# A change to a kernel

A Trainium2 kernel in raw Bass. Each change is traced through the code before it is run; then its result is given, and at the end why.

## The inputs

From the reference program:

~~~python
kernel_name = 'mk_lm_tower_d1_tok_ids1024_r4_347945'
~~~

The reference program's inputs, by name, type and shape:

~~~text
x: int32 [64, 256]
L0_tok_embed_table: float32 [32768, 256]
L0_attn_Wf: float32 [256, 256]
L0_attn_Wi: float32 [256, 256]
L0_attn_Wh: float32 [256, 256]
L0_ffn_fast_b: float32 [16, 16]
L0_ffn_w_fc: float32 [1024, 256]
L0_ffn_w_proj: float32 [256, 1024]
L0_ffn_u: float32 [1024, 16]
L0_ffn_v: float32 [16, 256]
L0_ffn_gate: float32 []
~~~

## The kernel

This version passes the check below. Parts that the changes do not touch are left out, as marked.

~~~python
from contextlib import ExitStack
import concourse.bass as bass
from concourse import mybir
ALU = mybir.AluOpType
ACT = mybir.ActivationFunctionType
AX = mybir.AxisListType.X
F32 = mybir.dt.float32
F16 = mybir.dt.float16
BF16 = mybir.dt.bfloat16
I32 = mybir.dt.int32
P = 128
SEQS, T = 64, 256
D = 256
V = 32768
HID = 1024
R = 16
CHUNK = 512
N = SEQS * T // CHUNK
TILES = CHUNK // P
KD = D // P
FC = HID // P
EPS = 1e-5
FMAX = 3.4028234663852886e38
# ... lines 24 to 27 left out
FIRST_LOOP, LAST_LOOP = 3, N - 4
def build(nc, ids, table, wf, wi, wh, fast_b, w_fc, w_proj, u, v, gate, out):
    ctx = ExitStack()
    with ctx:
        def sb(name, shape, dt=F32):
            return ctx.enter_context(nc.sbuf_tensor(name, shape, dt))
        def sem(name):
            return ctx.enter_context(nc.semaphore(name))
        ident = sb("ident", [P, P])
        w_hi = sb("w_hi", [P, KD, 6, P], F16)
        w_lo = sb("w_lo", [P, KD, 6, P], F16)
        w_back = sb("w_back", [P, 6])
        fc_t = sb("fc_t", [P, KD, HID], BF16)
        low_a = sb("low_a", [P, KD, P], F16)
        low_u = sb("low_u", [P, HID], F16)
        relu_scale = sb("relu_scale", [P, FC])
        proj_t = sb("proj_t", [P, FC, D], BF16)
        proj_scale = sb("proj_scale", [P, D])
        minus_half = sb("minus_half", [P, TILES])
# ... lines 47 to 54 stand in the diff
        moments = [sb(f"moments{k}", [P, TILES, 2]) for k in range(2)]
# ... lines 56 to 63 stand in the diff
        cand_lin = sb("cand_lin", [P, KD, CHUNK])
        cand = sb("cand", [P, KD, CHUNK])
        value = sb("value", [P, KD, CHUNK])
        hid = sb("hid", [P, KD, CHUNK])
        low = sb("low", [P, CHUNK], F16)
        relu = sb("relu", [P, 2, 2, CHUNK])
        sq = sb("sq", [P, 2, 2, CHUNK])
        sq_hi = sb("sq_hi", [P, FC, CHUNK], F16)
        sq_lo = sb("sq_lo", [P, FC, CHUNK], F16)
        y_sb = sb("y_sb", [P, TILES, D])
        out_sb = sb("out_sb", [P, 2, TILES, D])
        ids_sb = sb("ids_sb", [P, P], I32)
        ids_f = sb("ids_f", [P, 4, P])
        w_raw = sb("w_raw", [P, 6, D])
# ... lines 78 to 80 left out
        fc_raw = sb("fc_raw", [P, FC, D])
        fc_a = sb("fc_a", [P, FC, D])
        fc_b = sb("fc_b", [P, FC, D], BF16)
# ... lines 84 to 93 left out
        u_hi = sb("u_hi", [P, FC, R], F16)
# ... lines 95 to 107 left out
        v_sb = sb("v_sb", [R, D])
        fb_sb = sb("fb_sb", [R, R])
        fb_t = sb("fb_t", [R, R])
        a_sb = sb("a_sb", [R, D])
        a_sq = sb("a_sq", [R, D])
        a_ss = sb("a_ss", [R, 1])
        a_norm = sb("a_norm", [R, 1])
        a_pow = sb("a_pow", [R, 1], I32)
        a_inv = sb("a_inv", [R, 1])
        a_nb = sb("a_nb", [R, P])
        plus_half = sb("plus_half", [R, 1])
        ones = sb("ones", [P, P])
        a_hi = sb("a_hi", [P, KD, R], F16)
        turned = ctx.enter_context(nc.psum_tensor("turned", [P, 1024], F32))
        y_ps = ctx.enter_context(nc.psum_tensor("y_ps", [P, TILES, D], F32))
# ... lines 123 to 129 stand in the diff
        ids_in, w_in, fc_in, pj_in, low_in = (sem(x) for x in ("ids_in", "w_in", "fc_in", "pj_in", "low_in"))
        blank_ready, ident_ready, consts_ready = sem("blank_ready"), sem("ident_ready"), sem("consts_ready")
        dve_chain = sem("dve_chain")
        ids_turned, idx_ready, ids_masked = sem("ids_turned"), sem("idx_ready"), sem("ids_masked")
        w_scaled, w_turned, w_hi_ready, w_lo_ready = (sem(x) for x in ("w_scaled", "w_turned", "w_hi_ready", "w_lo_ready"))
        fb_turned, fb_ready, a_ready, a_copied, a_summed, a_rooted, a_scaled, a_turned, low_a_ready = (sem(x) for x in (
            "fb_turned", "fb_ready", "a_ready", "a_copied", "a_summed", "a_rooted", "a_scaled", "a_turned", "low_a_ready"))
        anorm_spread, bound_set, bound_spread, u_ready, u_turned, u_copied = (sem(x) for x in (
            "anorm_spread", "bound_set", "bound_spread", "u_ready", "u_turned", "u_copied"))
        abs_summed, u_scaled, diag_ready, scales_set = (sem(x) for x in (
# ... lines 140 to 159 stand in the diff
        value_ready = sem("value_ready")
        scanned = sem("scanned")
        hid_turned = sem("hid_turned")
        h1_ready = sem("h1_ready")
        low_done = sem("low_done")
        low_hi_ready = sem("low_hi_ready")
        low_ready = sem("low_ready")
        fc_done = sem("fc_done")
        relu_ready = sem("relu_ready")
        sq_ready = sem("sq_ready")
        sq_hi_ready = sem("sq_hi_ready")
        sq_lo_ready = sem("sq_lo_ready")
# ... lines 172 to 175 left out
        def wait(eng, s, count):
            if not isinstance(count, int) or count > 0:
                eng.wait_ge(s, count)
        def pass_on(eng, passed, n):
            if not isinstance(n, int):
                eng.sem_inc(passed, 1)
        def steps(eng, step):
            for n in range(FIRST_LOOP):
                step(n, n // 2, n % 2)
            with eng.Fori(0, (LAST_LOOP + 1 - FIRST_LOOP) // 2) as i:
                step(i * 2 + FIRST_LOOP, i + FIRST_LOOP // 2, FIRST_LOOP % 2)
                step(i * 2 + FIRST_LOOP + 1, i + (FIRST_LOOP + 1) // 2, (FIRST_LOOP + 1) % 2)
            for n in range(LAST_LOOP + 1, N + 1):
# ... lines 189 to 194 stand in the diff
            sp.dma_start(ids_sb[:, :], ids.rearrange("b (h p) -> (b h) p", p=P)).then_inc(ids_in, 16)
            for g, w in enumerate((wf, wi, wh)):
                sp.dma_start(w_raw[:, 2 * g:2 * g + 2, :], w.rearrange("(h p) d -> p h d", p=P)).then_inc(w_in, 16)
            sp.dma_start(v_sb[:, :], v[:, :]).then_inc(low_in, 16)
            sp.dma_start(fb_sb[:, :], fast_b[:, :]).then_inc(low_in, 16)
            sp.dma_start(gate_sb[:, :], gate.partition_broadcast(P)).then_inc(low_in, 16)
# ... lines 201 to 207 stand in the diff
                first = sp.snap(m * CHUNK) if not isinstance(m, int) else m * CHUNK
                sp.wait_ge(out_ready, m + 1)
                sp.dma_start(out[bass.ds(first, CHUNK), :].rearrange("(j p) d -> p j d", p=P),
                             out_sb[:, even, :, :]).then_inc(stored[even], 16)
            steps(sp, step)
            for s in stored:
                sp.wait_ge(s, 16 * (N // 2))
        @block.gpsimd
        def _(pool):
            pool.memset(ident[:, :], 0.0).then_inc(blank_ready, 1)
            pool.memset(minus_half[:, :], -0.5).then_inc(consts_ready, 1)
            pool.memset(plus_half[:, :], 0.5).then_inc(consts_ready, 1)
            pool.memset(ones[:, :], 1.0).then_inc(consts_ready, 1)
            pool.wait_ge(blank_ready, 1)
# ... lines 222 to 228 stand in the diff
                pool.tensor_copy(idx_now[:, par, :], idx_all[:, bass.ds(c * TILES, TILES)]).then_inc(idx_set, 1)
                pool.wait_ge(raw_cleared, c + 1)
                pool.wait_ge(idx_set, c + 1)
                pass_on(pool, pool_passed, c)
                for j in range(TILES):
                    pool.indirect_dma_start(
                        rows_raw[:, par, j, :], None, table,
                        bass.IndirectOffsetOnAxis(ap=idx_now[:, par, j:j + 1], axis=0),
                        bounds_check=V - 1, oob_is_err=False).then_inc(gathered[par], 16)
            def root(k, c):
                pool.wait_ge(moments_ready[k], TILES * (c + 1))
                pass_on(pool, pool_passed, c)
                pool.tensor_scalar(var_eps[k][:, :], moments[k][:, :, 1], EPS, None, ALU.add)\
# ... lines 242 to 254 left out
            def step(n, h, par):
                m = n - 1
                first = isinstance(n, int) and n == 1
                if known_below(n, N - 1) and not first:
                    root(0, n + 1)
                if isinstance(n, int) and n == 0:
# ... lines 261 to 264 left out
                if known_below(n, N):
                    for e in range(KD):
                        pool.wait_ge(cand_ready, 2 * n + e + 1)
                        wait(pool, scanned, 4 * (n - 1) + 2 * e + 2)
# ... lines 269 to 271 left out
                if isinstance(n, int) and n == 0:
                    root(1, n)
                    pool.wait_ge(u_scaled, 1)
                    pool.tensor_tensor(u_diag[:, :, :], ident[:, :].unsqueeze(1).to_broadcast([P, FC, P]),
                                       u_inv[:, :].unsqueeze(2).to_broadcast([P, FC, P]), ALU.mult)\
                        .then_inc(diag_ready, 1)
                if first:
                    root(0, n + 1)
                if known_below(n, N - 3) and not (isinstance(n, int) and n == 0):
                    clear(n + 3, 1 - par)
                    gather(n + 3, 1 - par)
                if not isinstance(n, int) or 0 < n < N:
                    root(1, n)
                if not isinstance(n, int) or n > 0:
                    wait(pool, stored[1 - par], (h if par else h - 1) * 16)
                    pool.wait_ge(h1_ready, m + 1)
                    pool.wait_ge(y_scaled, m + 1)
                    pool.tensor_tensor(out_sb[:, 1 - par, :, :], y_sb[:, :, :], h1[:, 1 - par, :, :], ALU.add)\
                        .then_inc(out_ready, 1)
            steps(pool, step)
        @block.scalar
        def _(act):
            act.wait_ge(fc_in, 16)
            for g in range(FC):
                act.activation(fc_a[:, g, :], fc_raw[:, g, :], ACT.Abs, accum_out=fc_s[:, 0, g:g + 1])\
                    .then_inc(abs_summed, 1)
            for b in range(3):
                act.wait_ge(w_turned, b + 1)
                act.activation(w_hi[:, :, :, :].rearrange("p k g e -> p (k g e)")[:, b * 512:(b + 1) * 512],
                               bank[b][:, :], ACT.Copy).then_inc(w_hi_ready, 1)
            act.wait_ge(pj_in, 16)
            for k in range(KD):
# ... lines 304 to 311 stand in the diff
                wait(act, fc_done, FC * m)
                act.activation(low[:, :], bank[0][:, :], ACT.Copy).then_inc(low_hi_ready, 1)
            def copy_fc(b):
                k, g = divmod(4 * b, FC)
                act.wait_ge(fc_turned, b + 1)
                act.activation(fc_t[:, k, g * P:(g + 4) * P], fc_area[b], ACT.Copy).then_inc(fc_copied, 1)
            def copy_proj(b):
                act.wait_ge(pj_turned, b + 1)
                act.activation(proj_t[:, 2 * b:2 * b + 2, :], y_ps[:, 2 * (b % 2):2 * (b % 2) + 2, :], ACT.Copy)\
                    .then_inc(pj_copied, 1)
            def step(n, h, par):
# ... lines 323 to 333 stand in the diff
                                (forget, ACT.Sigmoid, 0.0), (inp, ACT.Sigmoid, 0.0),
                                (cand_sig, ACT.Sigmoid, 0.0), (cand_lin, ACT.Identity, 0.5))):
                            g = min(q, 2)
                            act.wait_ge(gate_done, 6 * n + 3 * e + g + 1)
                            if q == 0:
                                wait(act, scanned, 4 * (n - 1) + 2 * e + 2)
                            if q == 1:
                                wait(act, value_ready, 2 * (n - 1) + e + 1)
                            if q >= 2:
# ... lines 343 to 350 stand in the diff
                            if isinstance(n, int) and (n, e, q) == (0, 0, 1):
                                act.wait_ge(a_ready, 1)
# ... lines 353 to 359 stand in the diff
                                    copy_fc(b)
                elif back:
                    low_high(m)
                if isinstance(n, int) and n == 1:
                    for b in range(2, 4):
                        copy_fc(b)
                    for b in range(2):
                        act.wait_ge(u_turned, b + 1)
                        act.activation(low_u[:, b * 512:(b + 1) * 512], y_half[b], ACT.Copy)\
                            .then_inc(u_copied, 1)
                for p in range(FC // 2):
                    if back:
                        for f in (2 * p, 2 * p + 1):
                            act.wait_ge(fc_done, FC * m + f + 1)
                            wait(act, sq_ready, 4 * m + p - 1)
                            act.activation(relu[:, p % 2, f % 2, :], bank[fc_bank[f]][:, :], ACT.Relu,
                                           scale=relu_scale[:, f:f + 1]).then_inc(relu_ready, 1)
                        act.wait_ge(relu_ready, FC * m + 2 * p + 2)
# ... lines 378 to 389 stand in the diff
            pe.wait_ge(ident_ready, 1)
            pe.wait_ge(ids_masked, 1)
            pe.transpose(y_ps[:, 0, 0:P], ids_f[:, 3, :], ident[:, :]).then_inc(ids_turned, 1)
            pe.wait_ge(w_scaled, 1)
            for b in range(3):
                for q in range(4):
                    k, g = divmod(4 * b + q, 6)
                    ins = pe.transpose(bank[b][:, q * P:(q + 1) * P], w_raw[:, g, k * P:(k + 1) * P], ident[:, :])
                ins.then_inc(w_turned, 1)
            def low_rank_product(p):
                if p == 0:
                    pe.wait_ge(low_in, 64)
                    pe.transpose(y_ps[0:R, 2, 32:32 + R], fb_sb[:, :], ident[0:R, 0:R]).then_inc(fb_turned, 1)
                if p == 1:
                    pe.wait_ge(fb_ready, 1)
                    pe.matmul(y_ps[0:R, 1, :], fb_t[:, :], v_sb[:, :], start=True, stop=True).then_inc(a_ready, 1)
                if p == 5:
                    pe.wait_ge(a_scaled, 2)
                    for k in range(KD):
                        pe.transpose(y_ps[:, 2, 64 + k * R:64 + (k + 1) * R], a_sb[:, k * P:(k + 1) * P],
# ... lines 410 to 423 stand in the diff
            def spread_proj_scale():
                pe.wait_ge(scales_set, KD)
                for k in range(KD):
                    ins = pe.matmul(y_ps[:, 3, k * P:(k + 1) * P], pj_b[:, k, :], ident[:, :], start=True, stop=True)
                ins.then_inc(pj_spread, 1)
            def turn_fc(b):
                if b >= 2:
                    pe.wait_ge(fc_copied, b - 1)
                for q in range(4):
                    k, g = divmod(4 * b + q, FC)
                    ins = pe.matmul(fc_area[b][:, q * P:(q + 1) * P], fc_b[:, g, k * P:(k + 1) * P], u_diag[:, g, :],
                                    start=True, stop=True)
                ins.then_inc(fc_turned, 1)
            def turn_u():
                for b in range(2):
                    pe.wait_ge(u_ready, b + 1)
                    for q in range(4):
                        ins = pe.transpose(y_half[b][:, q * P:(q + 1) * P],
                                           u_parts[:, 4 * b + q, :, :, :, :].rearrange("p a b c r -> p (a b c r)"),
                                           ident[:, :])
                    ins.then_inc(u_turned, 1)
            def turn_proj(b):
                pe.wait_ge(pj_ready, KD)
                if b < 2:
                    pe.wait_ge(u_copied, 2)
                else:
                    pe.wait_ge(pj_copied, b - 1)
                for f in range(2):
                    for k in range(KD):
                        ins = pe.transpose(y_ps[:, 2 * (b % 2) + f, k * P:(k + 1) * P],
# ... lines 454 to 461 stand in the diff
                    pe.wait_ge(gate_taken, 8 * n + 1)
# ... lines 463 to 478 stand in the diff
                            wait(pe, relu_ready, FC * (n - 2) + (6, 7, 8, 5)[p])
                            if isinstance(n, int) and n == 1:
                                pe.wait_ge(gate_taken, 8)
                            if isinstance(n, int) and n == 0:
                                pe.wait_ge(w_lo_ready, 3)
                        else:
                            pe.wait_ge(gate_taken, 8 * n + (2, 4)[p - 4])
# ... lines 486 to 516 stand in the diff
                    for b in range(2, 4):
                        turn_fc(b)
                    turn_u()
                    pe.wait_ge(fc_copied, 4)
                    pe.wait_ge(u_copied, 2)
                    pe.wait_ge(u_ready, 2)
                for f in range(FC):
                    if back:
                        if f == 1:
                            pe.wait_ge(low_ready, m + 1)
                            pe.wait_ge(low_hi_ready, m + 1)
                        elif f > 3:
                            pe.wait_ge(relu_ready, FC * m + f - 3)
                        elif front:
                            pe.wait_ge(gate_taken, 8 * n + (5, 0, 6, 8)[f])
                        else:
# ... lines 533 to 562 stand in the diff
                        pe.wait_ge(pj_copied, 4)
                    for f in range(FC):
                        if f % 2 == 0:
                            pe.wait_ge(sq_hi_ready, 4 * m + f // 2 + 1)
                            pe.wait_ge(sq_lo_ready, 4 * m + f // 2 + 1)
                        for j in range(TILES):
                            for part in (sq_hi, sq_lo):
                                ins = pe.matmul(y_ps[:, j, :], part[:, f, j * P:(j + 1) * P], proj_t[:, f, :],
                                                start=(f == 0 and j % 2 == 0 and part is sq_hi),
                                                stop=(f == FC - 1 and part is sq_lo), skip_group_check=True)
                    ins.then_inc(y_done, 1)
            steps(pe, step)
        @block.vector
        def _(dve):
            chain = [0]
            def mark(ins):
                chain[0] += 1
                return ins.then_inc(dve_chain, 1)
# ... lines 581 to 587 left out
            mark(dve.tensor_tensor(ids_f[:, 0, :], ids_f[:, 0, :], ids_f[:, 1, :], ALU.add))
# ... lines 589 to 593 left out
            mark(dve.scalar_tensor_tensor(ids_f[:, 1, :], ids_f[:, 0, :], -float(V), ids_f[:, 2, :], ALU.add, ALU.mult))
            settle()
            dve.tensor_scalar(ids_f[:, 3, :], ids_f[:, 1, :], float(V), None, ALU.add).then_inc(ids_masked, 1)
# ... lines 597 to 600 left out
            settle()
            mark(dve.tensor_scalar(w_max[:, :], w_max[:, :], 2.0 ** -60, None, ALU.max))
            settle()
            mark(dve.tensor_scalar(w_pow[:, :], w_max[:, :].bitcast(I32), EXPONENT, None, ALU.bitwise_and))
            settle()
            mark(dve.tensor_scalar(w_back[:, :], w_pow[:, :].bitcast(F32), 1 / W_TOP, None, ALU.mult))
            settle()
            mark(dve.reciprocal(w_inv[:, :], w_back[:, :]))
            settle()
            for g in range(6):
                ins = mark(dve.tensor_scalar(w_raw[:, g, :], w_raw[:, g, :], w_inv[:, g:g + 1], None, ALU.mult))
            settle()
            dve.tensor_copy(w_max[:, 0:1], w_inv[:, 0:1]).then_inc(w_scaled, 1)
# ... lines 614 to 626 stand in the diff
                dve.wait_ge(stats_ready[k], TILES * (c + 1))
                pass_on(dve, dve_passed, c)
                for j in range(TILES):
# ... lines 630 to 642 stand in the diff
                mark(dve.tensor_scalar(a_norm[:, :], a_norm[:, :], 2.0 ** -60, None, ALU.max))
                settle()
                mark(dve.tensor_scalar(a_pow[:, :], a_norm[:, :].bitcast(I32), EXPONENT, None, ALU.bitwise_and))
                settle()
                mark(dve.reciprocal(a_inv[:, :], a_pow[:, :].bitcast(F32)))
                settle()
                dve.wait_ge(consts_ready, 3)
                dve.wait_ge(a_copied, 1)
                dve.tensor_scalar(a_sb[:, :], a_sb[:, :], a_inv[:, :], LOW_TOP, ALU.mult, ALU.mult).then_inc(a_scaled, 1)
# ... lines 652 to 657 stand in the diff
                low_av = low_a[:, :, :].rearrange("p k (s a u r) -> p k s a u r", s=2, a=2, u=2)
                for s in range(2):
                    for q in range(2):
                        mark(dve.tensor_copy(low_av[:, :, s, 0, q, :], a_hi[:, :, :]))
                        mark(dve.tensor_tensor(low_av[:, :, s, 1, q, :], a_cols, a_hi[:, :, :], ALU.subtract))
                settle()
                dve.tensor_copy(a_nb[:, 0:1], a_inv[:, :]).then_inc(low_a_ready, 1)
            def over_rank(column):
                return column.unsqueeze(2).to_broadcast([P, FC, R])
            def halve_scales(scales, summed, width):
                dve.wait_ge(abs_summed, summed)
                mark(dve.tensor_scalar(scales[:, 0, :], scales[:, 0, :], 1 / width, 1e-5, ALU.mult, ALU.max))
# ... lines 670 to 676 left out
            def make_ternary(weights, below, scales, ternary, parts, ready):
                settle()
                for g in range(parts):
                    dve.scalar_tensor_tensor(ternary[:, g, :], weights[:, g, :], scales[:, 1, g:g + 1],
                                             below[:, g, :], ALU.is_gt, ALU.subtract).then_inc(ready, 1)
            def scale_u():
                dve.wait_ge(anorm_spread, 1)
# ... lines 684 to 689 left out
                mark(dve.tensor_reduce(u_sum[:, :], u_0[:, :, :], AX, ALU.add, apply_absolute_value=True))
# ... lines 691 to 695 left out
                mark(dve.scalar_tensor_tensor(bound[:, :], fc_s[:, 0, :], 256.0, bound[:, :], ALU.mult, ALU.add))
# ... lines 697 to 709 left out
            def split_u():
# ... lines 711 to 716 left out
                for q in range(4):
                    mark(dve.tensor_copy(u_parts[:, :, q // 2, q % 2, 0, :], u_hi[:, :, :]))
                    mark(dve.tensor_tensor(u_parts[:, :, q // 2, q % 2, 1, :], u_1[:, :, :], u_hi[:, :, :], ALU.subtract))
                settle()
                dve.tensor_copy(bound_2[:, :], bound_1[:, :]).then_inc(u_ready, 1)
            def set_output_scales():
# ... lines 723 to 725 left out
                mark(dve.tensor_reduce(bound_2[:, :], y_ps[:, 2, P:D], AX, ALU.max))
# ... lines 727 to 738 left out
            halve_scales(fc_s, FC, D)
            mark_below(fc_raw, fc_a, fc_s, range(2))
            guard(0, 64, 0)
            guard_sum(0, 0)
            dve.wait_ge(h0_ready, 1)
            measure(0, 0, h0[:, 0, :, :])
            for b in range(3):
                dve.wait_ge(w_hi_ready, b + 1)
                whole = [w[:, :, :, :].rearrange("p k g e -> p (k g e)")[:, b * 512:(b + 1) * 512] for w in (w_hi, w_lo)]
                dve.tensor_tensor(whole[1], bank[b][:, :], whole[0], ALU.subtract).then_inc(w_lo_ready, 1)
            normalise(0, 0, h0[:, 0, :, :])
            guard(1, 64, 1)
            guard_sum(1, 1)
            x_low(0, 0)
            def step(n, h, par):
# ... lines 754 to 762 stand in the diff
                    measure(0, n + 1, h0[:, 1 - par, :, :])
                if known_below(n, N - 1) and not first:
                    measure_next()
                if isinstance(n, int) and n == 0:
# ... lines 767 to 774 stand in the diff
                    dve.tensor_tensor(cand[:, e, :], cand_lin[:, e, :], cand_sig[:, e, :], ALU.max)\
                        .then_inc(cand_ready, 1)
                def scan(e):
                    dve.wait_ge(value_ready, 2 * n + e + 1)
                    wait(dve, hid_turned, n)
                    for s in range(CHUNK // T):
                        at = slice(s * T, (s + 1) * T)
                        dve.tensor_tensor_scan(hid[:, e, at], forget[:, e, at], value[:, e, at], 0.5,
                                               ALU.mult, ALU.add).then_inc(scanned, 1)
                if front:
                    candidate(0)
                if isinstance(n, int) and n == 0:
                    scale_low_rank()
                elif first:
                    split_u()
                elif known_below(n, N - 1) and not first:
# ... lines 791 to 796 stand in the diff
                        .then_inc(low_ready, 1)
                if known_below(n, N - 2):
                    guard(n + 2, 64 * (h + 2), par)
                if first:
                    set_output_scales()
                if front:
                    candidate(1)
                if isinstance(n, int) and n == 0:
                    x_low(0, 1)
                if first:
                    mark_below(pj_raw, pj_a, pj_s, range(KD))
                if front:
                    scan(1)
                if isinstance(n, int) and n == 0:
                    split_low_rank()
                if first:
                    make_ternary(pj_raw, pj_a, pj_s, pj_raw, KD, pj_ready)
                    measure_next()
                    normalise(0, n + 1, h0[:, 1 - par, :, :])
                for p in range(FC // 2):
                    if back:
                        dve.wait_ge(sq_ready, 4 * m + p + 1)
                        wait(dve, y_done, m)
                        dve.tensor_copy(sq_hi[:, 2 * p:2 * p + 2, :], sq[:, p % 2, :, :]).then_inc(sq_hi_ready, 1)
# ... lines 821 to 828 stand in the diff
                    wait(dve, out_ready, n - 1)
                    dve.tensor_tensor(h1[:, par, :, :], turned_rows, h0[:, par, :, :], ALU.add).then_inc(h1_ready, 1)
                    dve.wait_ge(h1_ready, n + 1)
                    measure(1, n, h1[:, par, :, :])
                if known_below(n, N - 2):
# ... lines 834 to 839 stand in the diff
                    spread_scales()
                if back:
                    dve.wait_ge(y_done, m + 1)
                    wait(dve, out_ready, m)
                    dve.wait_ge(u_ready, 2)
                    dve.tensor_tensor(y_sb[:, :, :], y_ps[:, :, :],
                                      proj_scale[:, :].unsqueeze(1).to_broadcast([P, TILES, D]), ALU.mult)\
                        .then_inc(y_scaled, 1)
            steps(dve, step)
def kernel(x, L0_tok_embed_table, L0_attn_Wf, L0_attn_Wi, L0_attn_Wh, L0_ffn_fast_b, L0_ffn_w_fc, L0_ffn_w_proj,
           L0_ffn_u, L0_ffn_v, L0_ffn_gate):
    import numpy as np
# ... lines 852 to 862 left out
    out = nc.dram_tensor("out", (SEQS * T, D), F32, kind="ExternalOutput").ap()
    build(nc, *aps, out)
    result = run_bass_kernel_spmd(nc, [arrays], core_ids=[0])
    return result.results[0]["out"].reshape(SEQS, T, D)
~~~

## The check

Each version is built for the chip and then run in the instruction-level simulator with its race detector on. The run must end, and the outputs must be finite and agree with the reference within bounds. A version can fail by a data race, a semaphore race, a deadlock, NaN or inf, wrong values, a read of memory that it has not written, or a refusal by the build. The simulator fills memory that was never written with NaN and refuses most reads of bytes that still belong to an earlier tile. The race detector takes semaphore waits and drains, with what follows from them, as order. Queue order serves between TensorE's matmuls and transposes, except in the row-tile case below; on another engine it does not order a compute instruction's write after an earlier compute instruction's read, whatever the distance. It also counts as data races, when nothing orders them, two engines on one PSUM bank and 32-partition quadrant, reads included; two matmuls from different row tiles of one tiling mode into one bank and quadrant; and two Pool instructions in which different Q7 cores both read or both write the same 16 partitions, the cores being counted from each operand's start partition. A wait on an engine's compute instruction covers its earlier compute instructions. Most reads of SBUF or PSUM bytes last written under another tensor's name are refused, padding included.

## Change 1, to the kernel above

~~~diff
--- before.py
+++ after.py
@@ -47,8 +47,7 @@
         idx_all = sb("idx_all", [P, N * TILES], I32)
         idx_now = sb("idx_now", [P, 2, TILES], I32)
         rows_raw = sb("rows_raw", [P, 2, TILES, D])
-        rows_pos = sb("rows_pos", [P, TILES, D])
-        rows_neg = sb("rows_neg", [P, TILES, D])
+        rows_fin = sb("rows_fin", [P, TILES, D])
         h0 = sb("h0", [P, 2, TILES, D])
         h1 = sb("h1", [P, 2, TILES, D])
         stats = [sb(f"stats{k}", [P, TILES, 6]) for k in range(2)]
@@ -56,8 +55,8 @@
         var_eps = [sb(f"var_eps{k}", [P, TILES]) for k in range(2)]
         rstd = [sb(f"rstd{k}", [P, TILES]) for k in range(2)]
         normed = [sb(f"normed{k}", [P, TILES, D]) for k in range(2)]
-        x_hi = [sb(f"x_hi{k}", [P, KD, CHUNK], F16) for k in range(2)]
-        x_lo = [sb(f"x_lo{k}", [P, KD, CHUNK], F16) for k in range(2)]
+        x_rows = [sb(f"x_rows{k}", [P, 2, TILES, D], F16) for k in range(2)]
+        x_cols = [sb(f"x_cols{k}", [P, 2 - k, 2, TILES, KD, P], F16) for k in range(2)]
         forget = sb("forget", [P, KD, CHUNK])
         inp = sb("inp", [P, KD, CHUNK])
         cand_sig = sb("cand_sig", [P, KD, CHUNK])
@@ -123,7 +122,6 @@
         bank = [ctx.enter_context(nc.psum_tensor(f"bank{k}", [P, CHUNK], F32)) for k in range(4)]
         gate_bank = (0, 1, 2, 3, 1, 2)
         fc_bank = (3, 0, 1, 2, 3, 0, 1, 2)
-        turned_cols = turned[:, :].rearrange("p (k t) -> p k t", k=KD)
         y_half = [y_ps[:, 2 * b:2 * b + 2, :].rearrange("p j d -> p (j d)") for b in range(2)]
         fc_area = [turned[:, 512 * (b % 2):512 * (b % 2 + 1)] for b in range(4)]
         turned_rows = turned[:, :].rearrange("p (j d) -> p j d", j=TILES)
@@ -140,20 +138,20 @@
             "abs_summed", "u_scaled", "diag_ready", "scales_set"))
         fc_ready, fc_turned, fc_copied, pj_ready, pj_turned, pj_copied, pj_spread = (sem(x) for x in (
             "fc_ready", "fc_turned", "fc_copied", "pj_ready", "pj_turned", "pj_copied", "pj_spread"))
-        pool_passed, dve_passed = sem("pool_passed"), sem("dve_passed")
+        pool_passed, dve_passed, sp_passed = sem("pool_passed"), sem("dve_passed"), sem("sp_passed")
         raw_cleared = sem("raw_cleared")
         idx_set = sem("idx_set")
         gathered = [sem("gathered_even"), sem("gathered_odd")]
-        raw_split = sem("raw_split")
+        raw_bounded = sem("raw_bounded")
         h0_ready = sem("h0_ready")
         stats_ready = [sem("stats_ready0"), sem("stats_ready1")]
         moments_ready = [sem("moments_ready0"), sem("moments_ready1")]
         var_ready = [sem("var_ready0"), sem("var_ready1")]
         rstd_ready = [sem("rstd_ready0"), sem("rstd_ready1")]
         normed_ready = [sem("normed_ready0"), sem("normed_ready1")]
-        x_turned = [sem("x_turned0"), sem("x_turned1")]
         x_hi_ready = [sem("x_hi_ready0"), sem("x_hi_ready1")]
         x_lo_ready = [sem("x_lo_ready0"), sem("x_lo_ready1")]
+        x_landed = [sem("x_landed0"), sem("x_landed1")]
         gate_done = sem("gate_done")
         gate_taken = sem("gate_taken")
         cand_ready = sem("cand_ready")
@@ -189,6 +187,8 @@
                 step(n, n // 2, n % 2)
         def known_below(n, limit):
             return not isinstance(n, int) or n < limit
+        def x_part(k, par, part):
+            return x_cols[k][:, par, part, :, :, :]
         block = ctx.enter_context(nc.Block())
         @block.sync
         def _(sp):
@@ -201,7 +201,23 @@
             sp.dma_start(u_raw[:, :, :], u.rearrange("(g p) r -> p g r", p=P)).then_inc(low_in, 16)
             sp.dma_start(fc_raw[:, :, :], w_fc.rearrange("(g p) d -> p g d", p=P)).then_inc(fc_in, 16)
             sp.dma_start(pj_raw[:, :, :], w_proj.rearrange("(g p) f -> p g f", p=P)).then_inc(pj_in, 16)
+            def turn_rows(k, c, par):
+                for part, ready in enumerate((x_hi_ready[k], x_lo_ready[k])):
+                    sp.wait_ge(ready, c + 1)
+                    pass_on(sp, sp_passed, c)
+                    sp.dma_start_transpose(x_part(k, par, part).rearrange("p j k t -> p (j k) t"),
+                                           x_rows[k][:, part, :, :].rearrange("p j d -> p (j d)"))\
+                        .then_inc(x_landed[k], 16)
+            turn_rows(0, 0, 0)
             def step(n, h, par):
+                if known_below(n, N - 1):
+                    wait(sp, gate_done, 6 * n)
+                    pass_on(sp, sp_passed, n)
+                    turn_rows(0, n + 1, 1 - par)
+                if known_below(n, N):
+                    wait(sp, fc_done, FC * n)
+                    pass_on(sp, sp_passed, n)
+                    turn_rows(1, n, 0)
                 if isinstance(n, int) and n == 0:
                     return
                 m, even = n - 1, 1 - par
@@ -222,7 +238,7 @@
             pool.affine_select(out=ident[:, :], in_=ident[:, :], compare_op=ALU.not_equal, fill=1.0, base=0,
                                pattern=[[-1, P]], channel_multiplier=1).then_inc(ident_ready, 1)
             def clear(c, par):
-                wait(pool, raw_split, 2 * (c - 1))
+                wait(pool, h0_ready, c - 1)
                 pass_on(pool, pool_passed, c)
                 pool.memset(rows_raw[:, par, :, :], 0.0).then_inc(raw_cleared, 1)
             def gather(c, par):
@@ -304,8 +320,9 @@
                 act.activation(pj_a[:, k, :], pj_raw[:, k, :], ACT.Abs, accum_out=pj_s[:, 0, k:k + 1])\
                     .then_inc(abs_summed, 1)
             def x_high(k, c):
-                act.wait_ge(x_turned[k], c + 1)
-                act.activation(x_hi[k][:, :, :], turned_cols, ACT.Copy).then_inc(x_hi_ready[k], 1)
+                act.wait_ge(normed_ready[k], TILES * (c + 1))
+                wait(act, x_landed[k], 32 * c)
+                act.activation(x_rows[k][:, 0, :, :], normed[k][:, :, :], ACT.Copy).then_inc(x_hi_ready[k], 1)
             x_high(0, 0)
             def low_high(m):
                 act.wait_ge(low_done, m + 1)
@@ -323,11 +340,6 @@
                 m = n - 1
                 front = known_below(n, N)
                 back = not isinstance(n, int) or n > 0
-                def columns():
-                    wait(act, fc_done, FC * m)
-                    x_high(1, m)
-                if back and not front:
-                    columns()
                 if front:
                     for e in range(KD):
                         for q, (dst, func, bias) in enumerate((
@@ -343,8 +355,6 @@
                                 wait(act, cand_ready, 2 * (n - 1) + e + 1)
                             act.activation(dst[:, e, :], bank[gate_bank[3 * e + g]][:, :], func, bias=bias,
                                            scale=w_back[:, 2 * g + e:2 * g + e + 1]).then_inc(gate_taken, 1)
-                            if back and (e, q) == (0, 1):
-                                columns()
                             if isinstance(n, int) and (n, e, q) == (0, 0, 0):
                                 act.wait_ge(fb_turned, 1)
                                 act.activation(fb_t[:, :], y_ps[0:R, 2, 32:32 + R], ACT.Copy).then_inc(fb_ready, 1)
@@ -353,7 +363,9 @@
                                 act.activation(a_sb[:, :], y_ps[0:R, 1, :], ACT.Copy).then_inc(a_copied, 1)
                                 act.activation(a_sq[:, :], y_ps[0:R, 1, :], ACT.Square, accum_out=a_ss[:, :])\
                                     .then_inc(a_summed, 1)
-                            if back and (e, q) == (1, 0):
+                            if (e, q) == (1, 0) and known_below(n, N - 1) and not (isinstance(n, int) and n == 1):
+                                x_high(0, n + 1)
+                            if back and (e, q) == (1, 1):
                                 low_high(m)
                             if isinstance(n, int) and (n, e, q) == (1, 1, 1):
                                 for b in range(2):
@@ -378,12 +390,13 @@
                         wait(act, sq_lo_ready, 4 * m + p - 1)
                         act.activation(sq[:, p % 2, :, :], relu[:, p % 2, :, :], ACT.Square)\
                             .then_inc(sq_ready, 1)
-                    if p == 1 and known_below(n, N - 1):
-                        act.wait_ge(gate_done, 6 * (n + 1))
-                        x_high(0, n + 1)
                     if isinstance(n, int) and n == 1:
+                        if p == 1:
+                            x_high(0, n + 1)
                         for b in ((0,), (1,), (2, 3), ())[p]:
                             copy_proj(b)
+                if front:
+                    x_high(1, n)
             steps(act, step)
         @block.tensor
         def _(pe):
@@ -410,14 +423,6 @@
                                      ident[0:R, 0:R]).then_inc(a_turned, 1)
                     pe.matmul(y_ps[:, 2, 0:R], a_nb[:, :], ident[0:R, 0:R], start=True, stop=True)\
                         .then_inc(anorm_spread, 1)
-            def turn(k, c):
-                pe.wait_ge(normed_ready[k], TILES * (c + 1))
-                for e in range(KD):
-                    for j in range(TILES):
-                        ins = pe.transpose(turned_cols[:, e, j * P:(j + 1) * P],
-                                           normed[k][:, j, e * P:(e + 1) * P], ident[:, :])
-                ins.then_inc(x_turned[k], 1)
-            turn(0, 0)
             def turn_bound():
                 pe.wait_ge(bound_set, 1)
                 pe.transpose(y_ps[:, 2, P:D], bound_b[:, :], ident[:, :]).then_inc(bound_spread, 1)
@@ -454,8 +459,7 @@
                                            pj_raw[:, k, (2 * b + f) * P:(2 * b + f + 1) * P], ident[:, :])
                 ins.then_inc(pj_turned, 1)
             def low_rank(n, m, front):
-                pe.wait_ge(x_hi_ready[1], m + 1)
-                pe.wait_ge(x_lo_ready[1], m + 1)
+                pe.wait_ge(x_landed[1], 32 * (m + 1))
                 if isinstance(n, int) and n == 1:
                     pe.wait_ge(low_a_ready, 1)
                 if front:
@@ -463,16 +467,16 @@
                 else:
                     pe.wait_ge(relu_ready, FC * (n - 2) + 6)
                 for k in range(KD):
-                    pe.matmul(bank[0][:, :], low_a[:, k, :], x_hi[1][:, k, :], start=(k == 0), stop=False)
-                    ins = pe.matmul(bank[0][:, :], low_a[:, k, :], x_lo[1][:, k, :], start=False, stop=(k == KD - 1))
+                    for part in range(2):
+                        ins = pe.matmul(bank[0][:, :], low_a[:, k, :], x_part(1, 0, part)[:, :, k, :],
+                                        start=(k == 0 and part == 0), stop=(k == KD - 1 and part == 1))
                 ins.then_inc(low_done, 1)
             def step(n, h, par):
                 m = n - 1
                 front = known_below(n, N)
                 back = not isinstance(n, int) or n > 0
                 if front:
-                    pe.wait_ge(x_hi_ready[0], n + 1)
-                    pe.wait_ge(x_lo_ready[0], n + 1)
+                    pe.wait_ge(x_landed[0], 32 * (n + 1))
                     for p in range(6):
                         e, g = divmod(p, 3)
                         if p < 4:
@@ -486,31 +490,24 @@
                         q = 2 * g + e
                         for k in range(KD):
                             for w in (w_hi, w_lo):
-                                for x in (x_hi, x_lo):
-                                    ins = pe.matmul(bank[gate_bank[p]][:, :], w[:, k, q, :], x[0][:, k, :],
-                                                    start=(k == 0 and w is w_hi and x is x_hi),
-                                                    stop=(k == KD - 1 and w is w_lo and x is x_lo))
+                                for part in range(2):
+                                    ins = pe.matmul(bank[gate_bank[p]][:, :], w[:, k, q, :],
+                                                    x_part(0, par, part)[:, :, k, :],
+                                                    start=(k == 0 and w is w_hi and part == 0),
+                                                    stop=(k == KD - 1 and w is w_lo and part == 1))
                         ins.then_inc(gate_done, 1)
-                        if back and p == 1:
-                            pe.wait_ge(h1_ready, n)
-                            turn(1, m)
-                        if back and p == 3:
+                        if back and p == 4:
                             low_rank(n, m, True)
                         if isinstance(n, int) and n == 0:
                             low_rank_product(p)
                         if isinstance(n, int) and (n, p) == (1, 4):
-                            pe.wait_ge(x_hi_ready[1], 1)
-                            pe.wait_ge(x_lo_ready[1], 1)
+                            pe.wait_ge(h1_ready, 1)
                             pe.wait_ge(fc_ready, FC)
                             pe.wait_ge(diag_ready, 1)
                             for b in range(2):
                                 turn_fc(b)
                 elif back:
-                    pe.wait_ge(h1_ready, n)
-                    turn(1, m)
                     low_rank(n, m, False)
-                if isinstance(n, int) and n == 0:
-                    turn(0, 1)
                 if isinstance(n, int) and n == 1:
                     turn_bound()
                     spread_proj_scale()
@@ -533,30 +530,23 @@
                             pe.wait_ge(relu_ready, FC * (n - 2) + (5, 0, 7, 8)[f])
                         dst = bank[fc_bank[f]]
                         for k in range(KD):
-                            pe.matmul(dst[:, :], fc_t[:, k, f * P:(f + 1) * P], x_hi[1][:, k, :],
-                                      start=(k == 0), stop=False)
-                            pe.matmul(dst[:, :], fc_t[:, k, f * P:(f + 1) * P], x_lo[1][:, k, :],
-                                      start=False, stop=False)
+                            for part in range(2):
+                                pe.matmul(dst[:, :], fc_t[:, k, f * P:(f + 1) * P], x_part(1, 0, part)[:, :, k, :],
+                                          start=(k == 0 and part == 0), stop=False)
                         if f == 0:
                             pe.wait_ge(low_ready, m + 1)
                         pe.matmul(dst[:, :], low_u[:, f * P:(f + 1) * P], low[:, :], start=False, stop=True)\
                             .then_inc(fc_done, 1)
-                    if f == 3 and known_below(n, N - 1) and not (isinstance(n, int) and n == 0):
-                        wait(pe, x_hi_ready[1], n)
-                        wait(pe, x_lo_ready[1], n)
-                        turn(0, n + 1)
                     if isinstance(n, int) and n == 1 and f in (1, 2, 4, 5):
                         turn_proj((1, 2, 4, 5).index(f))
-                if front:
-                    pe.wait_ge(scanned, 4 * (n + 1))
-                    ahead = min(n + 2, N) if isinstance(n, int) else n + 2
-                    pe.wait_ge(x_hi_ready[0], ahead)
-                    pe.wait_ge(x_lo_ready[0], ahead)
-                    for j in range(TILES):
-                        for e in range(KD):
-                            ins = pe.transpose(turned_rows[:, j, e * P:(e + 1) * P],
-                                               hid[:, e, j * P:(j + 1) * P], ident[:, :])
-                    ins.then_inc(hid_turned, 1)
+                    if front and f == 5:
+                        pe.wait_ge(scanned, 4 * (n + 1))
+                        wait(pe, h1_ready, n)
+                        for j in range(TILES):
+                            for e in range(KD):
+                                ins = pe.transpose(turned_rows[:, j, e * P:(e + 1) * P],
+                                                   hid[:, e, j * P:(j + 1) * P], ident[:, :])
+                        ins.then_inc(hid_turned, 1)
                 if back:
                     wait(pe, y_scaled, m)
                     if isinstance(n, int) and n == 1:
@@ -614,13 +604,12 @@
             def guard(c, wait_h, par):
                 dve.wait_ge(gathered[par], wait_h)
                 wait(dve, h0_ready, c)
-                dve.tensor_scalar(rows_pos[:, :, :], rows_raw[:, par, :, :], 0.0, FMAX, ALU.max, ALU.min)\
-                    .then_inc(raw_split, 1)
-                dve.tensor_scalar(rows_neg[:, :, :], rows_raw[:, par, :, :], 0.0, -FMAX, ALU.min, ALU.max)\
-                    .then_inc(raw_split, 1)
+                dve.tensor_scalar(rows_fin[:, :, :], rows_raw[:, par, :, :], -FMAX, FMAX, ALU.max, ALU.min)\
+                    .then_inc(raw_bounded, 1)
             def guard_sum(c, par):
-                dve.wait_ge(raw_split, 2 * (c + 1))
-                dve.tensor_tensor(h0[:, par, :, :], rows_pos[:, :, :], rows_neg[:, :, :], ALU.add).then_inc(h0_ready, 1)
+                dve.wait_ge(raw_bounded, c + 1)
+                dve.scalar_tensor_tensor(h0[:, par, :, :], rows_raw[:, par, :, :], 0.0, rows_fin[:, :, :],
+                                         ALU.min, ALU.max).then_inc(h0_ready, 1)
             def measure(k, c, rows):
                 for j in range(TILES):
                     dve.bn_stats(stats[k][:, j, :], rows[:, j, :]).then_inc(stats_ready[k], 1)
@@ -630,13 +619,14 @@
                     dve.bn_aggr(moments[k][:, j, :], stats[k][:, j, :]).then_inc(moments_ready[k], 1)
             def normalise(k, c, rows):
                 dve.wait_ge(rstd_ready[k], c + 1)
-                wait(dve, x_turned[k], c)
+                wait(dve, x_hi_ready[k], c)
+                wait(dve, x_lo_ready[k], c)
                 for j in range(TILES):
                     dve.tensor_scalar(normed[k][:, j, :], rows[:, j, :], moments[k][:, j, 0:1],
                                       rstd[k][:, j:j + 1], ALU.subtract, ALU.mult).then_inc(normed_ready[k], 1)
             def x_low(k, c):
                 dve.wait_ge(x_hi_ready[k], c + 1)
-                dve.tensor_tensor(x_lo[k][:, :, :], turned_cols, x_hi[k][:, :, :], ALU.subtract)\
+                dve.tensor_tensor(x_rows[k][:, 1, :, :], normed[k][:, :, :], x_rows[k][:, 0, :, :], ALU.subtract)\
                     .then_inc(x_lo_ready[k], 1)
             def scale_low_rank():
                 dve.wait_ge(a_rooted, 1)
@@ -652,6 +642,7 @@
                 dve.tensor_scalar(a_nb[:, :], ones[0:R, :], a_pow[:, :].bitcast(F32), None, ALU.mult).then_inc(a_scaled, 1)
             def split_low_rank():
                 dve.wait_ge(a_turned, KD)
+                dve.wait_ge(anorm_spread, 1)
                 a_cols = y_ps[:, 2, 64:64 + KD * R].rearrange("p (k r) -> p k r", k=KD)
                 mark(dve.tensor_copy(a_hi[:, :, :], a_cols))
                 settle()
@@ -754,9 +745,6 @@
                 m = n - 1
                 front = known_below(n, N)
                 back = not isinstance(n, int) or n > 0
-                def x_low_1(m):
-                    wait(dve, fc_done, FC * m)
-                    x_low(1, m)
                 first = isinstance(n, int) and n == 1
                 def measure_next():
                     dve.wait_ge(h0_ready, n + 2)
@@ -767,8 +755,6 @@
                     normalise(0, 1, h0[:, 1, :, :])
                     mark_below(fc_raw, fc_a, fc_s, range(2, FC))
                     make_ternary(fc_raw, fc_a, fc_s, fc_b, FC, fc_ready)
-                if back:
-                    x_low_1(m)
                 def candidate(e):
                     dve.wait_ge(gate_taken, 8 * n + 4 * e + 4)
                     wait(dve, value_ready, 2 * (n - 1) + e + 1)
@@ -791,6 +777,8 @@
                     normalise(0, n + 1, h0[:, 1 - par, :, :])
                 if front:
                     scan(0)
+                if known_below(n, N - 1) and not (isinstance(n, int) and n <= 1):
+                    x_low(0, n + 1)
                 if back:
                     dve.wait_ge(low_hi_ready, m + 1)
                     dve.tensor_tensor(low[64:P, :], bank[0][64:P, :], low[64:P, :], ALU.subtract)\
@@ -821,8 +809,7 @@
                         dve.wait_ge(sq_hi_ready, 4 * m + p + 1)
                         dve.tensor_tensor(sq_lo[:, 2 * p:2 * p + 2, :], sq[:, p % 2, :, :],
                                           sq_hi[:, 2 * p:2 * p + 2, :], ALU.subtract).then_inc(sq_lo_ready, 1)
-                    if p == 1 and known_below(n, N - 1) and not (isinstance(n, int) and n == 0):
-                        dve.wait_ge(gate_done, 6 * (n + 1))
+                    if p == 1 and first:
                         x_low(0, n + 1)
                 if front:
                     dve.wait_ge(hid_turned, n + 1)
@@ -834,6 +821,8 @@
                     guard_sum(n + 2, par)
                 if front:
                     normalise(1, n, h1[:, par, :, :])
+                if front:
+                    x_low(1, n)
                 if isinstance(n, int) and n == 0:
                     halve_scales(pj_s, FC + KD, HID)
                     scale_u()
~~~

### Trace

1. The hunks, in order.
- `rows_pos`/`rows_neg` become `rows_fin`.
- `x_hi`/`x_lo` become fp16 `x_rows[k]` and `x_cols[k]` (two slots for k=0, one for k=1).
- `turned_cols` goes.
- Semaphores: `sp_passed`, `raw_bounded` and `x_landed` arrive; `raw_split` and `x_turned` go.
- `x_part` is a view of `x_cols`.
- SP: `turn_rows` issues two transposing DMAs per chunk on `x_landed[k]`.
- Pool: `clear` waits on `h0_ready`.
- ACT: `x_high` copies `normed` to `x_rows`; `columns` goes; `x_high(0,n+1)` moves to (1,0), `low_high` to (1,1), `x_high(1,n)` to the end.
- PE: `turn` goes; matmuls read `x_part`; `low_rank` moves to p==4; `turn_fc` waits on `h1_ready`; the `hid` transposes move to f==5.
- DVE: `guard`, `guard_sum`, `normalise` and `x_low` are rewritten; `split_low_rank` gains `anorm_spread`; the `x_low` calls move.

2. Are the operands legal? The Trainium skill, "DMA: Bandwidth & Descriptors", asks that a transposing DMA be issued from SP or ACT, write SBUF, use a 2-byte dtype and have a partition count that is a multiple of 16. SP, fp16, `x_cols` and 128 partitions meet that, and SP is the only transposing stream. The source is [128, 1024] with column (j k e); the destination block `(j k)` receives [e, t]. The moving operand `[:, :, k, :]` is 4×128 = 512 columns in token order j·128+t, as before. Growth per partition: `x_rows` 8192 + `x_cols` 24576 − 8192 − 4096 = 20480 bytes. Several allocations are left out, so the total cannot be formed.

3. Does `guard_sum` give the old value? It computes max(min(x,0), clamp(x)). For finite x>0 that is x; for x<0 it is max(x,x) = x. Its read of `rows_raw` is new. `clear(c)` overwrites the slot of chunk c−2 after `h0_ready ≥ c−1`, which is the increment of `guard_sum(c−2)`: for c=4, count 3 comes from chunk 2. `rows_fin` is rewritten after `wait(dve, h0_ready, c)`. Both reuses are ordered.

4. Can different increments meet a wait on `x_landed[k]`? PE waits for 32(n+1), both parts in full. The high DMA of chunk c+1 needs `x_hi_ready ≥ c+2`, and `x_high` first runs `wait(act, x_landed[k], 32 * c)` for its own chunk: for c+1=1 that is 32. No later DMA can fill an earlier count.

5. Are `x_rows` and `x_cols` reused safely? Part 0 is covered by step 4. `x_low(k,c)` waits on `x_hi_ready ≥ c+1`, which follows that `x_landed` wait, so part 1 is free too. `x_cols[0]`, slot 1−par, was last read by the gates of step n−1; SP waits `gate_done ≥ 6n` (n=5: 30). `x_cols[1]` for chunk n was last read by the fc matmuls of chunk n−1; SP waits `fc_done ≥ 8n`. `normalise` waits on both ready counts of chunk c−1 before rewriting `normed`. Every first read follows a write under the same name.

6. Is there a cycle? Step 0: SP stops at `x_hi_ready[0] ≥ 2`; ACT at (1,0) needs `gate_done ≥ 4` and `normed_ready[0] ≥ 8`, given by `normalise(0, 1, ...)` early in DVE step 0. Step 1: `x_high(0,2)` at p==1 needs DVE's `normalise` before its p loop, which needs Pool's `root(0,2)` after both value products; all precede. Middle step n: PE f==5 waits `scanned ≥ 4(n+1)`; DVE scans before its p loop. ACT's `x_high(1,n)` needs DVE past `hid_turned`, which PE gives before the projection; `y_done` needs nothing of ACT after the four squares. Last steps: the gate stream ends at chunk 31 (count 1024), and `low_rank` at n=32 waits 32·32 = 1024, issued in SP step 31. No wait is left unmet.

7. PSUM `turned`. The `hid` transposes of step n wait `h1_ready ≥ n`, DVE's read for chunk n−1. At n=1 `turn_fc` waits `h1_ready ≥ 1`, and f==5 follows `fc_copied ≥ 4`. Bank 0: `low_rank` waits `gate_taken ≥ 8n+1`; f==1 waits `low_ready` and `low_hi_ready`. With `low_high` at (1,1), ACT needs `gate_done ≥ 6n+5` then `low_done`, both before PE's p=5, whose wait is `8n+4`. These hold.

8. Step 0, `y_ps`. It is 4096 bytes per partition: j=0,1 form one bank, j=2,3 another. ACT reads `y_ps[0:R, 1, :]`; DVE's `split_low_rank` reads j=2 after `anorm_spread ≥ 1`, PE's last write there in step 0. At n=1 `turn_bound` needs `bound_set`, set after those reads in DVE's step 0 through lines that are left out.

9. The removed `x_low_1(m)` carried, at the start of DVE step n, waits on `fc_done ≥ 8m` and `x_hi_ready[1] ≥ m+1`. Was `low` protected by them? ACT's `low_high` keeps `wait(act, fc_done, FC * m)`, and DVE's write follows `low_hi_ready`. `low` stays covered.

10. Does DVE rewrite `moments[0]` and `stats[0]` after its own reads? On VectorE queue order does not order a write after a read. `measure_next` in step n writes `moments[0]` by `bn_aggr`; the last read is `normalise(0, n)` in step n−1. In that step `x_low(0, n)` waits on `x_hi_ready[0] ≥ n+1`, and ACT incremented that after `normed_ready[0] ≥ 4(n+1)`. The chain closes it. For k=1, `x_low(1, n)` does the same before `measure(1, n+1)`.

11. `h0` and `h1`. `guard_sum(n+2, par)` writes `h0[par]` after `dve.wait_ge(h1_ready, n + 1)`, which covers the add and the earlier `normalise`. The write of `h1[par]` follows `x_low(1, n−1)`'s wait and `out_ready ≥ n−1`. `guard_sum`'s `raw_bounded` wait orders its read of `rows_fin`.

12. `hid`, with the transposes now earlier. `scan` waits `hid_turned ≥ n`. ACT's rewrite of `forget` waits on `scanned`. At n=0, f==5 is reached with `back` false and waits `scanned ≥ 4`; DVE gives scan(1) after `x_low(0, 1)`, whose `x_high(0,1)` came at (1,0). Chunk counts on `x_lo_ready[0]`: 0 in the prologue, 1 in step 0, 2 at p==1 of step 1, n+1 for n=2..30, each exactly once.

13. `rstd[k]` is rewritten by Pool's `root(k, c)` after `moments_ready ≥ 4(c+1)`. A wait on those DVE instructions covers the earlier `normalise(k, c−1)`. The rest of `root` is left out.

14. ACT's `relu`/`sq` and the banks in the fc loop keep their waits unchanged; the removed PE waits on `x_hi_ready`/`x_lo_ready` guarded only `turned` and `x_hi`/`x_lo`. One more removed ACT wait, `gate_done ≥ 6(n+1)` at p==1, guarded `x_hi[0]`, now replaced by the two slots and SP's `gate_done` wait.

15. Weighing. No printed line shows an unordered access, an ambiguous count or a cycle. Open points are the space total and the builder's handling of an SBUF-to-SBUF transpose into a three-dimensional view, neither decided by the printed lines. The riskiest new access is the transposing DMA into `x_cols[1]`, a single slot, closed by `wait(sp, fc_done, FC * n)`; next is the shared `x_landed[k]`, closed by `wait(act, x_landed[k], 32 * c)`. The version is expected to pass.

Verdict before the run: it passes the check (chance of passing: 62 in 100).

### Result

The version passed the check. It also gave the right result on a Trainium2 chip.

## Why change 1 passed

A near version failed with a data race:

~~~text
PsumBankConflict: PSUM bank conflict (core 0): DVE READ(y_ps) and the earlier PE WRITE(y_ps) both use PSUM bank 3, partitions 0-31, and nothing orders them: the earlier instruction is PE instruction #66 and engine DVE is only synchronized with PE instructions through #65.
Prior Instruction I-1384 :  PE Matmult out=[dt.float32@y_ps_set+512:[[1024, 128], [1, 16]]] in=[dt.float32@ident_set:[[128, 16], [1, 16]], dt.float32@a_nb_set:[[128, 16], [1, 128]]] start_tensor_calc=True stop_tensor_calc=True tile_size=(32, 128) tile_position=(0, 0)  update:S[anorm_spread]++1
[cut]
~~~

From that version to this one:

~~~diff
--- before.py
+++ after.py
@@ -213,7 +213,9 @@
                 if known_below(n, N - 1):
                     wait(sp, gate_done, 6 * n)
+                    pass_on(sp, sp_passed, n)
                     turn_rows(0, n + 1, 1 - par)
                 if known_below(n, N):
                     wait(sp, fc_done, FC * n)
+                    pass_on(sp, sp_passed, n)
                     turn_rows(1, n, 0)
                 if isinstance(n, int) and n == 0:
@@ -641,4 +643,5 @@
             def split_low_rank():
                 dve.wait_ge(a_turned, KD)
+                dve.wait_ge(anorm_spread, 1)
                 a_cols = y_ps[:, 2, 64:64 + KD * R].rearrange("p (k r) -> p k r", k=KD)
                 mark(dve.tensor_copy(a_hi[:, :, :], a_cols))
~~~

The tightest spot is `y_ps[:, 2, ...]` in step 0. For p == 5, PE issues the two `a_turned` transposes into columns 64 to 95, then the matmul into `y_ps[:, 2, 0:R]` that increments `anorm_spread`. `split_low_rank` reads `a_cols`, columns 64 to 95: other bytes, same bank.

The rule stands in the check, in the message and in the Trainium skill, "PSUM — Partial Sum Buffer": two engines on one bank and quadrant collide even on disjoint columns.

The original kernel has the same lines with only `dve.wait_ge(a_turned, KD)`. A chain protected them: `x_low(0, 1)` waited on `x_hi_ready[0]`, ACT raised that after `x_turned[0]`, and PE raised that in `turn(0, 1)`, issued after the matmul. The change removes `turn`; `x_high` now waits on `normed_ready` and `x_landed`, which do not cover that matmul.

The near version shows the gap. Its I-1384 writes `y_ps_set+512`, which is j = 2 (2 × 256), in bank 3, and updates `anorm_spread`. It is PE instruction #66, and DVE is synchronized only through #65, likely the second `a_turned` transpose. The DVE read is cut from the message; it is likely `tensor_copy(a_hi[:, :, :], a_cols)`. The added `dve.wait_ge(anorm_spread, 1)` orders the read after the matmul. This version also gave the right result on a chip; the near version on a chip: not run.

The trace in hindsight. Step 8 decided it, closing the j=2 read with `anorm_spread ≥ 1`. It did not see that removing `turn(0, 1)` made that wait necessary, and step 15 ranked the transposing DMAs as riskier.

Step 2 is false in "`x_cols` 24576" and "20480 bytes": `x_cols` takes 8192 + 4096 = 12288 bytes per partition, so growth is 8192 + 12288 − 8192 − 4096 = 8192.

Step 8's claim on `bound_set` and step 13's on `root` rested on left-out lines.

The result settles both open doubts: the space suffices, and the SBUF-to-SBUF transpose into the three-dimensional view builds and gave right values on the chip.

To carry over. When a change removes a TensorE stage and its semaphore, list the earlier PE writes that other engines' waits covered only through that semaphore. Check each PSUM read in the same bank and quadrant against them, disjoint columns included.
